# Adaptive-norm block with gated recurrence and top-6 mixture of experts

A Trainium2 kernel in raw Bass, and a series of changes to it. Each change is traced through the code, then its result is given.

The kernel first runs batch stages (modulation, gates and recurrence, projection, routing and shared experts), which also scatter each token's row to its six experts' regions of `xs`, and then works through 111 blocks of 128 rows. For each block, sync loads the rows, tensor transposes them, multiplies by the owning expert's up weights, transposes the activation in `turn_act` and multiplies by the down weights in `down_block`. Scalar makes rounded high parts and vector makes the remainders as low parts, so that float32r products keep extra precision. Block buffers such as `act_t`, `act_t_lo` and the PSUM banks `act_t_ps`, which are `pre[1]`, come in pairs indexed by `i % 2`. Counting semaphores such as `act_t_mm`, `act_t_hi_done`, `act_t_lo_done` and `y_mm` order the engines and guard each reuse.

## The inputs

The reference program's inputs, by name, type and shape:

~~~text
L0_attn_x: float32 [4, 512, 256]
L0_attn_W_in: float32 [256, 256]
L0_attn_W_gate: float32 [1024, 256]
L0_attn_b_gate: float32 [1024]
L0_attn_rms_w: float32 [64]
L0_attn_W_out: float32 [256, 256]
L0_ffn_gate_w: float32 [16, 256]
L0_ffn_w1: float32 [16, 352, 256]
L0_ffn_w2: float32 [16, 256, 176]
L0_ffn_shared_w1: float32 [704, 256]
L0_ffn_shared_w2: float32 [256, 352]
L0_c: float32 [4, 256]
L0_wmod: float32 [256, 1536]
~~~

## The kernel

This version passes the check below. Parts that the changes do not touch are left out, as marked.

~~~python
from contextlib import ExitStack
import numpy as np
import concourse.bass as bass
from concourse import mybir
F32 = mybir.dt.float32
F32R = mybir.dt.float32r
I32 = mybir.dt.int32
BF16 = mybir.dt.bfloat16
ALU = mybir.AluOpType
ACT = mybir.ActivationFunctionType
AX = mybir.AxisListType
P = 128
BATCH, SEQ, DIM = 4, 512, 256
HEADS, HEAD_DIM = 4, 64
EXPERTS, EXPERT_HIDDEN, TOP_K = 16, 176, 6
SHARED_HIDDEN = 352
LN_EPS, RMS_EPS, GATE_FLOOR = 1e-5, 1e-6, 0.25
KT = DIM // P
TT = SEQ // P
GATE_C, GATE_I, GATE_F, GATE_O = range(4)
REFERENCE_GATES = (3, 0, 1, 2)
HEADS_PER_TILE = P // HEAD_DIM
SHARED_SLOTS = -(-SHARED_HIDDEN // P)
ROUTED_SLOTS = EXPERTS * EXPERT_HIDDEN // P
SLOTS = SHARED_SLOTS + ROUTED_SLOTS
UP_COLS = KT * 2 * P
SLOT_COLS = UP_COLS + DIM
SHIFT_A, SCALE_A, GAIN_A, SHIFT_B, SCALE_B, GAIN_B = range(6)
MODS = 6
MAX8 = 8
BIG_PROB = 2.0
RSQRT_SEED = float(0x5F3759DF)
RSQRT_STEPS = 11
SHARED_COUNT = BATCH * SHARED_SLOTS
NORMS = KT * TT * HEADS_PER_TILE
PADDED = EXPERTS + MAX8 - TOP_K
TOKENS = BATCH * SEQ
REGION = TOKENS + P
DUMMY_ROW = EXPERTS * REGION
XS_ROWS = DUMMY_ROW + P
ID_COL = DIM
PROB_COL = DIM + 1
ROW_COLS = DIM + 1 + PADDED + 1
BLOCKS = (TOKENS * TOP_K + EXPERTS * (P - 1)) // P
REG_GROUP = 12
BLK_RING = 6
ID_RING = 8
HIDDEN_RING = 3
Y_RING = 4
ACCS = 3
SUM_RING = 4
PAD_GROUPS = 4
TAIL = P // 2
MAIN = EXPERT_HIDDEN - TAIL
EXPERT_UP = KT * 2 * EXPERT_HIDDEN
EXPERT_DOWN = 2 * DIM
UP_HI, UP_LO, DOWN_HI, DOWN_LO = 0, EXPERT_UP, 2 * EXPERT_UP, 2 * EXPERT_UP + EXPERT_DOWN
EXPERT_COLS = 2 * EXPERT_UP + 2 * EXPERT_DOWN
KEPT, ZONE_A, ZONE_B, ZONE_C = 4, 7, 9, 12
LATE_BLOCK = 4
WARM_UP = 12
def up_pieces():
    pieces = []
    for e in range(EXPERTS):
        at = 0
        while at < EXPERT_HIDDEN:
            row = e * EXPERT_HIDDEN + at
            n = min(EXPERT_HIDDEN - at, P - row % P)
            pieces.append((e, row // P, row % P, row % P + n, at))
            at += n
    return pieces
def down_pieces(e):
    pieces = []
    for tile, to, start, count in ((0, 0, 0, P), (1, 0, MAIN, TAIL), (1, TAIL, MAIN, TAIL)):
        at = 0
        while at < count:
            row = e * EXPERT_HIDDEN + start + at
            n = min(count - at, P - row % P)
            pieces.append((tile, to + at, to + at + n, row // P, row % P))
            at += n
    return pieces
UP_PIECES = up_pieces()
def gates(a):
    return [("split", a, 0), ("input_gates", a, 0), ("gated_input", a, 0), ("other_gates", a, 0), ("recurrence", a, 0),
            ("input_gates", a, 1), ("gated_input", a, 1), ("other_gates", a, 1)]
def cycle(a):
    b = a - 1
    stages = [
        ("load_wide", a), ("split", a, 0), ("ids", b), ("normed", b, 1),
        ("input_gates", a, 0), ("gated_input", a, 0), ("other_gates", a, 0), ("turn", b, 1), ("split", b, 1),
        ("recurrence", a, 0), ("input_gates", a, 1), ("logits", b), ("gated_input", a, 1), ("other_gates", a, 1),
        ("softmax", b), ("rows", b), ("recurrence", a, 1), ("select", b), ("shared_up", b, 0),
        ("mean_squares", a), ("shared_act", b, 0), ("rank", b), ("scatter", b), ("shared_up", b, 1),
        ("scale_w_out", a), ("spread", a), ("turn_spread", a), ("shared_act", b, 1),
# ... lines 95 to 111 left out
    def after(stage, *more):
        at = order.index(stage) + 1
        order[at:at] = more
# ... lines 115 to 126 left out
def adaln_program(nc, x_in, w_in, w_gate_t, b_gate, rms_w, w_out_t, router_t, shared_w, routed_w,
                  cond_t, w_mod, out):
    ctx = ExitStack()
    with ctx:
        def sb(name, shape, dt=F32, home=ctx):
            return home.enter_context(nc.sbuf_tensor(name, shape, dt))
        def sem(name):
            return ctx.enter_context(nc.semaphore(name))
        def bank(name):
            return ctx.enter_context(nc.psum_tensor(name, [P, SEQ], F32))
        mods_dram = nc.dram_tensor("mods_dram", [BATCH, 2 * DIM], F32, kind="Internal").ap()
        xs = nc.dram_tensor("xs", [XS_ROWS, ROW_COLS], F32, kind="Internal").ap()
        accs = [nc.dram_tensor(f"acc{i}", [REGION, DIM], F32, kind="Internal").ap() for i in range(ACCS)]
# ... lines 140 to 197 left out
        with ExitStack() as home:
# ... lines 199 to 213 left out
            NORM_KINDS = (("in", F32), ("seed", I32), ("y", I32), ("t", F32))
# ... lines 215 to 227 left out
            mask = [sb(f"mask{i}", [P, TT, EXPERTS], BF16, home) for i in range(2)]
            mask_sum = sb("mask_sum", [P, EXPERTS], F32, home)
            place = sb("place", [P, TT, EXPERTS], F32, home)
            place8 = sb("place8", [P, TT, MAX8], F32, home)
            place_at = [sb(f"place_at{i}", [P, TT, MAX8], I32, home) for i in range(2)]
        mod_rows = scratches[1].gate_o[0:BATCH, 0]
        gain_sign, gain_abs = (scratches[1].gate_f[0:BATCH, i] for i in range(2))
        with ExitStack() as home:
            acc_rows = [[sb(f"acc_rows{i}_{k}", [P, TT // 2, DIM], F32, home) for k in range(ACCS)]
                        for i in range(SUM_RING)]
        experts = sb("experts", [P, EXPERTS, EXPERT_COLS], F32R)
        y_rows = [sb(f"y_rows{i}", [P, DIM]) for i in range(Y_RING)]
        act_t = [sb(f"act_t{i}", [P, 2 * P], F32R) for i in range(2)]
        act_t_lo = [sb(f"act_t_lo{i}", [MAIN, P], F32R) for i in range(2)]
        h_t_hi = [sb(f"h_t_hi{i}", [P, DIM], F32R) for i in range(2)]
        h_t_lo = [sb(f"h_t_lo{i}", [P, DIM], F32R) for i in range(2)]
        block_act = [sb(f"block_act{i}", [P, EXPERT_HIDDEN]) for i in range(2)]
        matched = [sb(f"matched{i}", [P, EXPERTS]) for i in range(2)]
        weight_of = [sb(f"weight_of{i}", [P, 1]) for i in range(2)]
        row_ids = [sb(f"row_ids{i}", [P, 1], I32) for i in range(ID_RING)]
        pre = [[bank(f"pre{i}_{k}") for k in range(2)] for i in range(2)]
        gate_ps, up_ps = bank("gate_ps"), bank("up_ps")
        route_ps = [bank(f"route_ps{i}") for i in range(2)]
        combined_ps = [gate_ps, up_ps]
        mod_ps = route_ps[1][:, 0:4 * KT * BATCH]
        mod_rows_ps = pre[1][0][0:BATCH, :]
        h_t_ps, act_t_ps, both_ps, y_ps = pre[0], pre[1], [gate_ps, up_ps], route_ps
        def logits_ps(b):
            return route_ps[b % 2][:, 0:TT * EXPERTS]
        def rank_ps(b):
            return route_ps[b % 2][:, TT * EXPERTS:2 * TT * EXPERTS]
# ... lines 259 to 281 left out
        def pair(name):
            return [sem(f"{name}{p}") for p in range(2)]
# ... lines 284 to 306 left out
        h_t_mm, h_t_hi_done, h_t_lo_done, weight_done, id_done, both_mm, block_tanh, block_silu, block_act_done = (
            sem(n) for n in ("h_t_mm", "h_t_hi_done", "h_t_lo_done", "weight_done", "id_done", "both_mm", "block_tanh",
                             "block_silu", "block_act_done"))
        act_t_mm, act_t_hi_done, act_t_lo_done, y_mm, y_done = (sem(n) for n in (
            "act_t_mm", "act_t_hi_done", "act_t_lo_done", "y_mm", "y_done"))
        acc_sum0, acc_sum1, acc_scaled, out_ready = (sem(n) for n in (
            "acc_sum0", "acc_sum1", "acc_scaled", "out_ready"))
        MOD_STEPS, MOD_ROW_STEPS = 2, 6
        CONSTS = 11 + HEADS_PER_TILE
        CHUNKS = 2 * BATCH
        NORM_STEPS = 1 + RSQRT_STEPS
        SCATTERS = 16 * TT * TOP_K
        TABLE_STEPS = 14
        order = schedule()
        def up_part(e, at):
            return experts[:, e, at:at + EXPERT_UP]
        def down_part(e, at):
            return experts[:, e, at:at + EXPERT_DOWN]
        def up_raw(e):
            return expert_raw[e][:, UP_LO:UP_LO + EXPERT_UP]
        def down_raw(e):
            return expert_raw[e][:, DOWN_LO:DOWN_LO + EXPERT_DOWN]
        def pad_group(e):
            return e * PAD_GROUPS // EXPERTS
        def added_by(i):
            return 16 * (i // ACCS + 1)
        x_in_rows = x_in.rearrange("b (t p) d -> b p t d", p=P)
        out_rows = out.rearrange("b (t p) d -> b p t d", p=P)
        w_mod_rows = w_mod.rearrange("(k p) m -> p k m", p=P)
        w_gate_rows = w_gate_t.rearrange("(k p) m -> p k m", p=P)
        FIRST_MODS = (SCALE_A + 1) * DIM
        up_parts_of = {e: [piece[1:] for piece in UP_PIECES if piece[0] == e] for e in range(EXPERTS)}
        down_parts_of = {e: down_pieces(e) for e in range(EXPERTS)}
        def sync(e):
            def load_wide(b):
                if b >= 2:
                    e.wait_ge(w_scaled_done, b - 1)
                e.dma_start(scratches[b % 2].gain[:, :, :], mods_dram[b:b + 1, 0:DIM].rearrange(
                    "o (m d) -> o m d", d=DIM).broadcast_to([P, 1, DIM])).then_inc(gain_in[b % 2], 16)
            def store_mod_rows():
                e.wait_ge(mod_rows_made, MOD_ROW_STEPS)
                e.dma_start(mods_dram, mod_rows).then_inc(mods_stored, 16)
                e.wait_ge(mods_stored, 16)
                load_wide(0)
                e.dma_start(gain_b_wide[:, :, :], mods_dram[:, DIM:2 * DIM].rearrange(
                    "(o b) d -> o b d", o=1).broadcast_to([P, BATCH, DIM])).then_inc(gain_b_in, 16)
            def clear():
                e.wait_ge(zeroed, 2)
                e.wait_ge(consts_made, CONSTS)
                for acc in accs[1:]:
                    e.dma_start(acc.rearrange("(p t) d -> p t d", p=P), zero.rearrange(
                        "p (o d) -> p o d", o=1).broadcast_to([P, REGION // P, DIM])).then_inc(cleared, 16)
                e.dma_start(accs[0][TOKENS:REGION, :], zero).then_inc(cleared, 16)
                e.dma_start(xs[DUMMY_ROW:DUMMY_ROW + P, :], pad_rows[:, :]).then_inc(cleared, 16)
            def home_free(x):
                if x == 0:
                    e.wait_ge(combined, 2 * KT)
                    e.wait_ge(mod_rows_mm, 1)
                    e.wait_ge(mod_mm, 2)
                    e.wait_ge(shared_lo_done, SHARED_SLOTS)
                elif x == KEPT:
                    e.wait_ge(shared_up_mm, SHARED_SLOTS * (BATCH - 1))
                elif x == ZONE_A:
                    e.wait_ge(projected, 2 * BATCH)
                elif x == ZONE_B:
                    e.wait_ge(rows_mm, 2 * BATCH)
                    e.wait_ge(lo_done[1], KT * BATCH)
                    e.wait_ge(scattered[0], SCATTERS * BATCH // 2)
                elif x == ZONE_C:
                    e.wait_ge(shared_stored, 16 * BATCH)
            def load_expert(x):
                home_free(x)
                up = up_raw(x).rearrange("p (n c) -> p n c", n=2 * KT)
                for s, a, b, at in up_parts_of[x]:
                    e.dma_start(up[:, :, at:at + b - a], routed_w[:, s, 0:UP_COLS].rearrange(
                        "p (n c) -> p n c", n=2 * KT)[:, :, a:b]).then_inc(pair_in[x // 2], 16)
                for tile, a, b, s, row in down_parts_of[x]:
                    e.dma_start(expert_raw[x][a:b, DOWN_LO + tile * DIM:DOWN_LO + (tile + 1) * DIM],
                                routed_w[row:row + b - a, s, UP_COLS:SLOT_COLS]).then_inc(pair_in[x // 2], 16)
            def table():
                e.wait_ge(table_steps, 1)
                regs = [e.alloc_register(f"pad_at{i}") for i in range(EXPERTS)]
                e.load(regs, pad_at[0:1, :])
                for x in range(EXPERTS):
                    at = e.snap(regs[x], min_val=0, max_val=DUMMY_ROW - P)
                    e.dma_start(xs[bass.ds(at, P), :], pad_rows[:, :]).then_inc(pads_in[pad_group(x)], 16)
            e.dma_start(x_rows[0][:, :, :], x_in_rows[0]).then_inc(x_loaded[0], 16)
            e.dma_start(w_in_raw[:, :, :], w_in.rearrange("(k p) m -> p k m", p=P)).then_inc(w_in_in, 16)
            e.dma_start(w_gate_raw[:, :, 0:SEQ], w_gate_rows[:, :, 0:SEQ]).then_inc(w_gate_in[0], 16)
            e.dma_start(w_mod_raw[:, :, 0:FIRST_MODS], w_mod_rows[:, :, 0:FIRST_MODS]).then_inc(first_mods_in, 16)
# ... lines 397 to 415 left out
            for i in range(BLOCKS):
# ... lines 417 to 428 left out
                row = e.snap(regs[i // REG_GROUP % 2][i % REG_GROUP], min_val=0, max_val=DUMMY_ROW)
                e.dma_start(blk[i % BLK_RING][:, :], xs[bass.ds(row, P), :]).then_inc(blk_in[i % BLK_RING], 16)
                if i == BLK_RING - 1:
                    for x in range(ZONE_C, EXPERTS):
# ... lines 433 to 435 left out
            def load_sums(n):
                if n >= SUM_RING:
                    e.wait_ge(out_ready, n - SUM_RING + 1)
                for k in range(ACCS):
                    e.dma_start(acc_rows[n % SUM_RING][k][:, :, :], accs[k][n * SEQ // 2:(n + 1) * SEQ // 2, :].rearrange(
                        "(t p) d -> p t d", p=P)).then_inc(acc_in[n % SUM_RING], 16)
            for n in range(CHUNKS + SUM_RING):
                if n >= SUM_RING:
                    b, rows = (n - SUM_RING) // 2, slice((n - SUM_RING) % 2 * 2, (n - SUM_RING) % 2 * 2 + 2)
                    e.wait_ge(out_ready, n - SUM_RING + 1)
                    e.dma_start(out_rows[b][:, rows, :], x_rows[b][:, rows, :]).then_inc(out_stored, 16)
                if n < CHUNKS:
                    load_sums(n)
            e.wait_ge(out_stored, 16 * CHUNKS)
        def tensor(e):
            emptied = {}
            def wait_emptied(ps):
                if id(ps) in emptied:
                    e.wait_ge(*emptied[id(ps)])
            def split_products(dst, pairs, start=True, stop=True):
                n = 0
                for (a_hi, a_lo), (b_hi, b_lo) in pairs:
                    for a, b in ((a_hi, b_hi), (a_hi, b_lo), (a_lo, b_hi)):
                        n += 1
                        m = e.matmul(dst, a, b, start=start and n == 1, stop=stop and n == 3 * len(pairs))
                return m
            def warm_up(n):
                for _ in range(n):
                    e.matmul(gate_ps[:, 0:P], ident[:, :], ident[:, :], start=True, stop=True)
# ... lines 465 to 476 left out
            def mods(p):
# ... lines 478 to 480 left out
                for n in range(2 * KT):
                    for k in range(KT):
                        at = (2 * KT * p + n) * BATCH
                        m = e.matmul(mod_ps[:, at:at + BATCH], w_mod_raw[:, k, (first + n) * P:(first + n + 1) * P],
                                     cond_silu[:, k, :], start=k == 0, stop=k == KT - 1)
                m.then_inc(mod_mm, 1)
                emptied[id(route_ps[1])] = (mod_made, MOD_STEPS * p + 1)
            def make_mod_rows():
                e.wait_ge(other_mods_in, 16)
                for i, which in enumerate((GAIN_A, GAIN_B)):
                    for k in range(KT):
                        m = e.matmul(mod_rows_ps[:, i * DIM:(i + 1) * DIM], cond_silu[:, k, :],
                                     w_mod_raw[:, k, which * DIM:(which + 1) * DIM], start=k == 0, stop=k == KT - 1)
                m.then_inc(mod_rows_mm, 1)
                emptied[id(pre[1][0])] = (mod_rows_made, 1)
            def turn(b, p):
# ... lines 497 to 504 left out
            def gate(b, ps, which, k):
                cols, w = slice((which * KT + k) * P, (which * KT + k + 1) * P), scratches[b % 2]
                wait_emptied(ps)
                return split_products(ps[:, :], [
                    ((w_gates_hi[:, kk, cols], w_gates_lo[:, kk, cols]), (w.hi[:, kk, :], w.lo[:, kk, :]))
                    for kk in range(KT)])
# ... lines 511 to 518 left out
            def other_gates(b, k):
                banks = pre[b % 2]
                if b == 0 and k == 0:
                    e.wait_ge(gates_lo_done, 2 * KT)
                for i, which in enumerate((GATE_F, GATE_O)):
                    gate(b, banks[i], which, k).then_inc(other_gates_mm, 1)
                    emptied[id(banks[i])] = (other_gates_done, 4 * b + 2 * k + i + 1)
# ... lines 526 to 560 left out
            def logits(b):
# ... lines 562 to 570 left out
                m.then_inc(logits_mm, 1)
            def rows(b):
                w, banks = scratches[b % 2], pre[b % 2]
                for half in range(2):
# ... lines 575 to 582 left out
            def rank(b):
# ... lines 584 to 592 left out
                e.matmul(ps, ones[:, :], carry[:, b:b + 1, :].broadcast_to([P, TT, EXPERTS]),
                         start=False, stop=True).then_inc(rank_mm, 1)
                emptied[id(route_ps[b % 2])] = (place_done, b + 1)
            def shared_up(b, s):
# ... lines 597 to 601 left out
                for part, ps, done, emptier in ((0, gate_ps, shared_gate_mm, silu_done), (1, up_ps, shared_up_mm, act_done)):
                    wait_emptied(ps)
                    pairs = []
                    for k in range(KT):
                        cols = slice((2 * k + part) * P, (2 * k + part + 1) * P)
                        pairs.append(((shared_up_hi[:, s, cols], shared_up_lo[:, s, cols]),
                                      (w.hi[:, k, :], w.lo[:, k, :])))
                    split_products(ps[:, :], pairs).then_inc(done, 1)
                    emptied[id(ps)] = (emptier, n + 1)
            def shared_down(b, s):
# ... lines 612 to 625 left out
            def table():
                e.wait_ge(carried, BATCH)
                wait_emptied(route_ps[0])
                e.matmul(count_ps, ones[:, :], carry[:, BATCH, :], start=True, stop=True).then_inc(count_mm, 1)
                e.wait_ge(table_steps, TABLE_STEPS)
                for i in range(2):
                    m = e.matmul(table_ps[:, i * (BLOCKS + 1):(i + 1) * (BLOCKS + 1)], ones[:, :], spread_table[:, i, :],
                                 start=True, stop=True)
                m.then_inc(table_mm, 1)
                emptied[id(route_ps[0])] = (tables_made, 3)
# ... lines 636 to 645 left out
            def turn_block(i):
                ps = h_t_ps[i % 2]
                e.wait_ge(blk_in[i % BLK_RING], 16 * (i // BLK_RING + 1))
                if i < 2:
                    wait_emptied(ps)
                else:
                    e.wait_ge(h_t_lo_done, i - 1)
                for k in range(KT):
                    m = e.transpose(ps[:, k * P:(k + 1) * P], blk[i % BLK_RING][:, k * P:(k + 1) * P], ident[:, :])
                m.then_inc(h_t_mm, 1)
            def up_block(i):
# ... lines 657 to 669 left out
                e.wait_ge(h_t_lo_done, i + 1)
                split_products(ps[:, 0:2 * EXPERT_HIDDEN], [
                    ((h_t_hi[i % 2][:, k * P:(k + 1) * P], h_t_lo[i % 2][:, k * P:(k + 1) * P]),
                     tuple(experts[:, bass.ds(owners[i], 1), at + k * 2 * EXPERT_HIDDEN:at + (k + 1) * 2 * EXPERT_HIDDEN]
                           for at in (UP_HI, UP_LO))) for k in range(KT)]).then_inc(both_mm, 1)
            def turn_act(i):
                ps = act_t_ps[i % 2]
                if i < 2:
                    wait_emptied(ps)
                else:
                    e.wait_ge(act_t_lo_done, i - 1)
                e.wait_ge(block_act_done, i + 1)
                e.transpose(ps[:, 0:P], block_act[i % 2][:, 0:P], ident[:, :])
                e.transpose(ps[0:TAIL, P:2 * P], block_act[i % 2][:, MAIN:EXPERT_HIDDEN], ident[:, :]).then_inc(act_t_mm, 1)
            def down_block(i):
                ps, x = y_ps[i % 2], min(i, EXPERTS - 1)
                if i < EXPERTS:
                    e.wait_ge(expert_down_lo, x + 1)
                if i < 2:
                    wait_emptied(ps)
                else:
                    e.wait_ge(y_done, i - 1)
                e.wait_ge(act_t_lo_done, i + 1)
                main, main_lo, tail = act_t[i % 2][0:MAIN, 0:P], act_t_lo[i % 2][:, :], act_t[i % 2][:, P:2 * P]
                def down(rows, at):
                    return experts[0:rows, bass.ds(owners[i], 1), at:at + DIM]
                e.matmul(ps[:, 0:DIM], main, down(MAIN, DOWN_HI), start=True, stop=False)
                e.matmul(ps[:, 0:DIM], main, down(MAIN, DOWN_LO), start=False, stop=False)
                e.matmul(ps[:, 0:DIM], main_lo, down(MAIN, DOWN_HI), start=False, stop=False)
                e.matmul(ps[:, 0:DIM], tail, down(P, DOWN_HI + DIM), start=False, stop=False)
                e.matmul(ps[:, 0:DIM], tail[0:TAIL], down(TAIL, DOWN_LO + DIM), start=False, stop=True).then_inc(y_mm, 1)
            for i in range(BLOCKS + 3):
                if i < BLOCKS:
                    turn_block(i)
                if 0 <= i - 1 < BLOCKS:
                    up_block(i - 1)
                if 0 <= i - 2 < BLOCKS:
                    turn_act(i - 2)
                if i - 3 >= 0:
                    down_block(i - 3)
        def scalar(e):
            def combine_weights(half):
                cols = slice(half * SEQ, (half + 1) * SEQ)
                for k in range(KT):
                    e.wait_ge(combined, half * KT + k + 1)
                    e.copy(w_gates_hi[:, k, cols], combined_ps[k][:, :]).then_inc(gates_hi_done, 1)
            def normed(b, p):
                w = scratches[b % 2]
# ... lines 718 to 730 left out
            def turn(b, p):
# ... lines 732 to 740 left out
                for k in range(KT):
# ... lines 742 to 745 left out
                    e.activation(w.hi[:, k, :], banks[k][:, :], ACT.Identity, bias=shift,
                                 scale=scale).then_inc(hi_done[p], 1)
            def rows(b):
                if b >= 2:
                    e.wait_ge(scattered[b % 2], SCATTERS * (b // 2))
                for half in range(2):
                    e.wait_ge(rows_mm, 2 * b + half + 1)
                    e.copy(payload[b % 2][:, half * 2:half * 2 + 2, 0:DIM], pre[b % 2][half][:, :].rearrange(
                        "p (t d) -> p t d", d=DIM)).then_inc(payload_rows, 1)
# ... lines 755 to 780 left out
            def recurrence(b, k):
                w = scratches[b % 2]
                e.wait_ge(cell_done, KT * b + k + 1)
                e.activation(w.square[:, k, :], w.cell[:, k, :], ACT.Square).then_inc(square_done, 1)
            def cell_out(b):
                w = scratches[b % 2]
                for k in range(KT):
                    e.wait_ge(cell_normed, KT * b + k + 1)
                    e.activation(w.cell_tanh[:, k, :], w.cell[:, k, :], ACT.Tanh,
                                 scale=rms_scale[:, 0:1]).then_inc(cell_tanh_done, 1)
            def logits(b):
                e.wait_ge(shifted, b + 1)
                e.activation(exps[:, :, :], exps[:, :, :], ACT.Exp).then_inc(exps_done, 1)
            def split_shared(s):
                if s == 0:
                    e.wait_ge(shared_in, 32)
                e.copy(shared_up_hi[:, s, :], shared_raw[:, s, :]).then_inc(shared_hi_done, 1)
            def shared_act(b, s):
                n = b * SHARED_SLOTS + s
                e.wait_ge(shared_gate_mm, n + 1)
                if n >= HIDDEN_RING:
                    e.wait_ge(shared_down_mm, n - HIDDEN_RING + 1)
                e.activation(hidden[n % HIDDEN_RING][:, :], gate_ps[:, :], ACT.Tanh, scale=0.5).then_inc(tanh_done, 1)
# ... lines 804 to 813 left out
            def split_expert(x):
                e.wait_ge(pair_in[x // 2], 16 * sum(len(up_parts_of[y]) + len(down_parts_of[y]) for y in (x, x ^ 1)))
                e.copy(up_part(x, UP_HI), up_raw(x)).then_inc(expert_up_hi, 1)
                e.copy(down_part(x, DOWN_HI), down_raw(x)).then_inc(expert_down_hi, 1)
            e.dma_start(cond[:, :, :], cond_t.rearrange("(k p) b -> p k b", p=P)).then_inc(cond_in, 16)
            e.wait_ge(cond_in, 16)
# ... lines 820 to 827 left out
            def split_block(i):
                e.wait_ge(h_t_mm, i + 1)
                if i >= 2:
                    e.wait_ge(both_mm, i - 1)
                e.copy(h_t_hi[i % 2][:, :], h_t_ps[i % 2][:, 0:DIM]).then_inc(h_t_hi_done, 1)
                if i >= ID_RING:
                    e.wait_ge(added[(i - ID_RING) % ACCS], added_by(i - ID_RING))
                e.wait_ge(blk_in[i % BLK_RING], 16 * (i // BLK_RING + 1))
                e.copy(row_ids[i % ID_RING][:, :], blk[i % BLK_RING][:, ID_COL:ID_COL + 1].bitcast(I32)).then_inc(
                    id_done, 1)
            def tanh_block(i):
                e.wait_ge(both_mm, i + 1)
                if i >= 2:
                    e.wait_ge(act_t_mm, i - 1)
                e.activation(block_act[i % 2][:, :], both_ps[i % 2][:, 0:EXPERT_HIDDEN], ACT.Tanh,
                             scale=0.5).then_inc(block_tanh, 1)
            def split_act(i):
                e.wait_ge(act_t_mm, i + 1)
                if i >= 2:
                    e.wait_ge(y_mm, i - 1)
                e.copy(act_t[i % 2][0:MAIN, 0:P], act_t_ps[i % 2][0:MAIN, 0:P])
                e.copy(act_t[i % 2][0:TAIL, P:2 * P], act_t_ps[i % 2][0:TAIL, P:2 * P]).then_inc(act_t_hi_done, 1)
            def take_y(i):
                e.wait_ge(y_mm, i + 1)
                if i >= Y_RING:
                    e.wait_ge(added[(i - Y_RING) % ACCS], added_by(i - Y_RING))
                e.copy(y_rows[i % Y_RING][:, :], y_ps[i % 2][:, 0:DIM]).then_inc(y_done, 1)
            for i in range(BLOCKS + 3):
                if i < BLOCKS:
                    split_block(i)
                if 0 <= i - 1 < BLOCKS:
                    tanh_block(i - 1)
                if 0 <= i - 2 < BLOCKS:
                    split_act(i - 2)
# ... lines 862 to 866 left out
        def vector(e):
            between = [iter(())]
            def beat():
                next(between[0], None)
            def settle():
                for _ in between[0]:
                    pass
            def start_between(steps):
                settle()
                between[0] = steps
            def rsqrt(value, seed, y, tmp, done, count):
                yf = y.bitcast(F32)
                e.wait_ge(done, count)
                e.tensor_scalar(seed, value.bitcast(I32), 1, None, ALU.logical_shift_right).then_inc(done, 1)
                yield
                e.wait_ge(done, count + 1)
                e.tensor_scalar(y, seed, -1.0, RSQRT_SEED, ALU.mult, ALU.add).then_inc(done, 1)
                yield
# ... lines 885 to 897 left out
            def mods(p):
                e.wait_ge(mod_mm, p + 1)
                rows, at = mod[:, 2 * p:2 * p + 2], 2 * KT * BATCH * p
                e.tensor_scalar(rows, mod_ps[:, at:at + 2 * KT * BATCH].rearrange("p (m k b) -> p m k b", m=2, k=KT), 0.5,
# ... lines 902 to 904 left out
            def mod_rows_steps():
                done, sign, size = mod_rows_made, gain_sign, gain_abs
                e.wait_ge(mod_rows_mm, 1)
                e.tensor_scalar(mod_rows, mod_rows_ps, 0.5, None, ALU.mult).then_inc(done, 1)
                yield
# ... lines 910 to 924 left out
            def make_mod_rows():
                start_between(mod_rows_steps())
                settle()
            def combine_weights(half):
                cols = slice(half * SEQ, (half + 1) * SEQ)
                for k in range(KT):
                    e.wait_ge(gates_hi_done, half * KT + k + 1)
                    e.tensor_tensor(w_gates_lo[:, k, cols], combined_ps[k][:, :], w_gates_hi[:, k, cols].bitcast(F32),
                                    ALU.subtract).then_inc(gates_lo_done, 1)
                    beat()
            def make_half_bias():
                e.wait_ge(small_in, 16 * (1 + HEADS_PER_TILE))
                e.tensor_scalar(half_bias[:, :], gate_bias[:, :], 0.5, None, ALU.mult).then_inc(half_bias_made, 1)
# ... lines 938 to 968 left out
            def normed(b, p):
                if p == 1 or b < 2:
                    settle()
            def split(b, p):
                w = scratches[b % 2]
                for k in range(KT):
                    e.wait_ge(hi_done[p], KT * b + k + 1)
                    e.tensor_tensor(w.lo[:, k, :], w.h_full[:, k, :], w.hi[:, k, :].bitcast(F32),
                                    ALU.subtract).then_inc(lo_done[p], 1)
                    beat()
            def gated_input(b, k):
                w = scratches[b % 2]
                e.wait_ge(input_gates_done, 4 * b + 2 * k + 2)
                e.tensor_tensor(w.gate_i[:, k, :], w.gate_i[:, k, :], w.gate_c[:, k, :], ALU.mult).then_inc(
                    gated_input_done, 1)
                beat()
# ... lines 985 to 1001 left out
            def mean_squares(b):
                value, seed, y, tmp = (v[:, :] for v in rms_of[b % 2])
                settle()
                e.wait_ge(mean_mm, b + 1)
                e.tensor_scalar(value, pre[b % 2][0][:, 0:NORMS], RMS_EPS, None, ALU.add).then_inc(rms_steps, 1)
                start_between(rsqrt(value, seed, y, tmp, rms_steps, NORM_STEPS * b + 1))
            def spread(b):
                w = scratches[b % 2]
                settle()
                e.wait_ge(rms_steps, NORM_STEPS * (b + 1))
                inv = rms_of[b % 2][2][:, :].bitcast(F32).rearrange("p (n o) -> p n o", o=1)
                e.tensor_copy(w.inv_rms_heads, inv.broadcast_to([P, NORMS, HEAD_DIM])).then_inc(spread_done, 1)
# ... lines 1014 to 1028 left out
            def project(b):
                for half in range(2):
                    rows = x_rows[b][:, half * 2:half * 2 + 2, :].rearrange("p t d -> p (t d)")
                    e.wait_ge(projected, 2 * b + half + 1)
                    e.tensor_tensor(rows, rows, pre[b % 2][half][:, :], ALU.add).then_inc(residual_done, 1)
                    beat()
            def by_expert(v):
                return v.rearrange("p (t o) -> p t o", o=1).broadcast_to([P, TT, EXPERTS])
            def logits(b):
                scores = logits_ps(b).rearrange("p (t x) -> p t x", x=EXPERTS)
                e.wait_ge(logits_mm, b + 1)
                e.tensor_reduce(neg_max[:, :], scores, AX.X, ALU.max, negate=True).then_inc(neg_max_done, 1)
                beat()
                e.wait_ge(neg_max_done, b + 1)
# ... lines 1043 to 1106 left out
            def split_shared(s):
                e.wait_ge(shared_hi_done, s + 1)
                e.tensor_tensor(shared_up_lo[:, s, :], shared_raw[:, s, :], shared_up_hi[:, s, :].bitcast(F32),
                                ALU.subtract).then_inc(shared_lo_done, 1)
                beat()
            def table():
                done = table_steps
                settle()
                e.wait_ge(count_mm, 1)
                e.tensor_scalar(pad_at[:, :], count_ps, -1.0, None, ALU.add).then_inc(done, 1)
                e.tensor_tensor(count_f[:, :], count_ps, region_ends[:, :], ALU.subtract).then_inc(done, 1)
                e.wait_ge(done, 2)
                e.tensor_scalar(count_i[:, :], count_f[:, :], P - 1.0, None, ALU.add).then_inc(done, 1)
                e.wait_ge(done, 3)
                e.tensor_scalar(count_i[:, :], count_i[:, :], 7, None, ALU.logical_shift_right).then_inc(done, 1)
                e.wait_ge(done, 4)
                e.tensor_scalar(block_count[:, :], count_i[:, :], 1.0, None, ALU.max).then_inc(done, 1)
                e.wait_ge(done, 5)
                e.tensor_tensor_scan(block_ends[:, :], ones[:, 0:EXPERTS], block_count[:, :], 0.0, ALU.mult,
                                     ALU.add).then_inc(done, 1)
                e.wait_ge(done, 6)
                e.scalar_tensor_tensor(out=compared[:, 0, :], in0=block_ends[:, :], scalar=block_ids[:, 0:1],
                                       in1=ones[:, 0:EXPERTS], op0=ALU.is_le, op1=ALU.mult,
                                       accum_out=owner[:, :]).then_inc(done, 1)
                e.scalar_tensor_tensor(out=compared[:, 1, :], in0=block_ends[:, :], scalar=block_ids[:, 0:1],
                                       in1=block_count[:, :], op0=ALU.is_le, op1=ALU.mult,
                                       accum_out=blocks_before[:, :]).then_inc(done, 1)
                e.wait_ge(done, 8)
                e.tensor_scalar(blocks_before[:, :], blocks_before[:, :], block_ids[:, 0:1], -float(P), ALU.subtract,
                                ALU.mult).then_inc(done, 1)
                e.wait_ge(done, 9)
                e.scalar_tensor_tensor(out=block_row[:, :], in0=owner[:, :], scalar=float(REGION),
                                       in1=blocks_before[:, :], op0=ALU.mult, op1=ALU.add).then_inc(done, 1)
                e.tensor_scalar(block_owner[:, :], owner[:, :], EXPERTS - 1.0, None, ALU.min).then_inc(done, 1)
                e.wait_ge(done, 11)
                e.tensor_scalar(block_row[:, :], block_row[:, :], float(DUMMY_ROW), None, ALU.min).then_inc(done, 1)
                e.tensor_scalar(spread_table[:, 0, :], ident[:, 0:BLOCKS + 1], block_owner[:, 0:1], None,
                                ALU.mult).then_inc(done, 1)
                e.wait_ge(done, 13)
                e.tensor_scalar(spread_table[:, 1, :], ident[:, 0:BLOCKS + 1], block_row[:, 0:1], None,
                                ALU.mult).then_inc(done, 1)
                e.wait_ge(table_mm, 1)
                e.tensor_copy(row_table[:, :], table_ps[:, BLOCKS + 1:2 * (BLOCKS + 1)]).then_inc(tables_made, 1)
                e.tensor_copy(owner_table[:, :], table_ps[:, 0:BLOCKS + 1]).then_inc(tables_made, 1)
                e.tensor_copy(owner_wide[:, :], table_ps[:, 0:BLOCKS + 1]).then_inc(tables_made, 1)
            def split_expert(x):
                e.wait_ge(expert_up_hi, x + 1)
                e.tensor_tensor(up_part(x, UP_LO), up_raw(x), up_part(x, UP_HI).bitcast(F32),
                                ALU.subtract).then_inc(expert_up_lo, 1)
                beat()
                e.wait_ge(expert_down_hi, x + 1)
                e.tensor_tensor(down_part(x, DOWN_LO), down_raw(x),
                                down_part(x, DOWN_HI).bitcast(F32), ALU.subtract).then_inc(expert_down_lo, 1)
                beat()
            e.wait_ge(cond_tanh_done, 1)
# ... lines 1162 to 1173 left out
            def split_block(i):
                e.wait_ge(h_t_hi_done, i + 1)
                if i >= 2:
                    e.wait_ge(both_mm, i - 1)
                e.tensor_tensor(h_t_lo[i % 2][:, :], h_t_ps[i % 2][:, 0:DIM], h_t_hi[i % 2][:, :].bitcast(F32),
                                ALU.subtract).then_inc(h_t_lo_done, 1)
            def weigh_block(i):
                if i >= 2:
# ... lines 1182 to 1187 left out
                                       op1=ALU.mult, accum_out=weight_of[i % 2][:, :]).then_inc(weight_done, 1)
            def act_block(i):
                buf, ps = block_act[i % 2], both_ps[i % 2]
                e.wait_ge(block_tanh, i + 1)
                e.scalar_tensor_tensor(out=buf[:, :], in0=buf[:, :], scalar=1.0, in1=ps[:, 0:EXPERT_HIDDEN],
                                       op0=ALU.add, op1=ALU.mult).then_inc(block_silu, 1)
                e.wait_ge(block_silu, i + 1)
                e.wait_ge(weight_done, i + 1)
                e.scalar_tensor_tensor(out=buf[:, :], in0=buf[:, :], scalar=weight_of[i % 2][:, 0:1],
                                       in1=ps[:, EXPERT_HIDDEN:2 * EXPERT_HIDDEN], op0=ALU.mult,
                                       op1=ALU.mult).then_inc(block_act_done, 1)
            def split_act(i):
                e.wait_ge(act_t_hi_done, i + 1)
                if i >= 2:
                    e.wait_ge(y_mm, i - 1)
                e.tensor_tensor(act_t_lo[i % 2][:, :], act_t_ps[i % 2][0:MAIN, 0:P],
                                act_t[i % 2][0:MAIN, 0:P].bitcast(F32), ALU.subtract)
                e.tensor_tensor(act_t[i % 2][TAIL:P, P:2 * P], act_t_ps[i % 2][0:TAIL, P:2 * P],
                                act_t[i % 2][0:TAIL, P:2 * P].bitcast(F32), ALU.subtract).then_inc(act_t_lo_done, 1)
            for i in range(BLOCKS + 2):
                if i < BLOCKS:
                    split_block(i)
                    weigh_block(i)
                if 0 <= i - 1 < BLOCKS:
                    act_block(i - 1)
                if i - 2 >= 0:
                    split_act(i - 2)
                x = ZONE_C + (i - LATE_BLOCK) // 2
                if i >= LATE_BLOCK and i % 2 == 0 and x < EXPERTS:
                    split_expert(x)
            e.wait_ge(gain_b_in, 16)
            for n in range(CHUNKS):
# ... lines 1220 to 1228 left out
                e.wait_ge(acc_scaled, n + 1)
                e.tensor_tensor(x_rows[b][:, rows, :], x_rows[b][:, rows, :], first, ALU.add).then_inc(out_ready, 1)
        def gpsimd(e):
            def ids(b):
                if b >= 2:
                    e.wait_ge(scattered[b % 2], SCATTERS * (b // 2))
                e.iota(payload[b % 2][:, :, ID_COL:ID_COL + 1].bitcast(I32), [[P, TT], [0, 1]], base=b * SEQ,
                       channel_multiplier=1).then_inc(ids_done, 1)
            def scatter(b):
# ... lines 1238 to 1240 left out
                for t in range(TT):
                    for n in range(TOP_K):
                        e.indirect_dma_start(xs, bass.IndirectOffsetOnAxis(ap=place_at[b % 2][:, t, n:n + 1], axis=0),
                                             payload[b % 2][:, t, :], None).then_inc(scattered[b % 2], 16)
            e.memset(ident[:, :], 0.0).then_inc(zeroed, 1)
            e.memset(zero, 0.0).then_inc(zeroed, 1)
            e.memset(head_mean[:, :], 0.0).then_inc(zeroed, 1)
# ... lines 1248 to 1264 left out
            e.iota(expert_ids[:, :], [[1, EXPERTS]], base=0, channel_multiplier=0,
                   allow_small_or_imprecise_dtypes=True).then_inc(consts_made, 1)
            e.iota(region_ends[:, :], [[REGION, EXPERTS]], base=1, channel_multiplier=0,
                   allow_small_or_imprecise_dtypes=True).then_inc(consts_made, 1)
            e.iota(block_ids[:, :], [[0, 1]], base=0, channel_multiplier=1,
                   allow_small_or_imprecise_dtypes=True).then_inc(consts_made, 1)
            e.memset(half_of[:, :], 0.5).then_inc(consts_made, 1)
            e.memset(ones_16[:, :], 1.0).then_inc(consts_made, 1)
# ... lines 1273 to 1293 left out
        block.gpsimd(gpsimd)
def slot_weights(gate, up, down):
    rows = gate.shape[0]
    slots = -(-rows // P)
# ... lines 1298 to 1307 left out
def kernel(**inputs):
# ... lines 1309 to 1331 left out
    args = [nc.dram_tensor(n, v.shape, mybir.dt.from_np(v.dtype), kind="ExternalInput").ap()
            for n, v in arrays.items()]
    args.append(nc.dram_tensor("out", (BATCH, SEQ, DIM), F32, kind="ExternalOutput").ap())
# ... lines 1335 to 1337 left out
~~~

## The check

Each version is built for the chip and then run in the instruction-level simulator with its race detector on. The run must end, and the outputs must be finite and agree with the reference within bounds. A version can fail by a data race (a PSUM bank conflict among them), a semaphore race, a deadlock, NaN or inf, wrong values, a read of memory that it has not written, or a refusal by the build. The simulator fills memory that was never written with NaN and refuses most reads of bytes that still belong to an earlier tile.

## Change 1, to the kernel above

~~~diff
--- before.py
+++ after.py
@@ -845,8 +845,7 @@
                 e.wait_ge(act_t_mm, i + 1)
                 if i >= 2:
                     e.wait_ge(y_mm, i - 1)
-                e.copy(act_t[i % 2][0:MAIN, 0:P], act_t_ps[i % 2][0:MAIN, 0:P])
-                e.copy(act_t[i % 2][0:TAIL, P:2 * P], act_t_ps[i % 2][0:TAIL, P:2 * P]).then_inc(act_t_hi_done, 1)
+                e.copy(act_t[i % 2][:, :], act_t_ps[i % 2][:, 0:2 * P]).then_inc(act_t_hi_done, 1)
             def take_y(i):
                 e.wait_ge(y_mm, i + 1)
                 if i >= Y_RING:
~~~

The change replaces scalar's two partial copies in split_act with one copy of act_t_ps[:, 0:2 * P] into the whole of act_t, with one increment of act_t_hi_done. Two things are to be checked: whether act_t_ps[TAIL:P, P:2 * P] has been written by the time the copy reads it, and whether vector's write to act_t[TAIL:P, P:2 * P] always lands after the copy and before down_block reads it.

`turn_act` transposes 128 columns into `ps[:, 0:P]` and 64 columns into `ps[0:TAIL, P:2 * P]`, so block i leaves partitions 64 to 127 of the second 128 columns alone. `act_t_ps` is `pre[1]`. For an odd batch `other_gates` runs `split_products(ps[:, :], ...)` on both its banks, all 128 partitions and 512 columns, and `wait_emptied(ps)` in the first two `turn_act` calls waits out such earlier contents. The copy therefore reads stale bytes there, but written ones.

The copy puts those stale values into `act_t[TAIL:P, P:2 * P]` and then raises `act_t_hi_done`. Vector waits for `i + 1`, and its second subtraction reads only partitions 0 to 63 and overwrites all 64 upper ones before raising `act_t_lo_done`, for which `down_block` waits at `i + 1`. No matmul sees the stale part.

On reuse, the copy waits for `y_mm` at `i - 1`, the last matmul of block i - 2 on this buffer. `turn_act` waits for `act_t_lo_done` at `i - 1`, so the bank is free too.

Verdict: it passes the check.

Result: the version passed the check.

## Change 2, to the kernel above

This one passes the check and is taken as given; a later change starts from it.

~~~diff
--- before.py
+++ after.py
@@ -380,8 +380,8 @@
                 for s, a, b, at in up_parts_of[x]:
                     e.dma_start(up[:, :, at:at + b - a], routed_w[:, s, 0:UP_COLS].rearrange(
                         "p (n c) -> p n c", n=2 * KT)[:, :, a:b]).then_inc(pair_in[x // 2], 16)
-                for tile, a, b, s, row in down_parts_of[x]:
-                    e.dma_start(expert_raw[x][a:b, DOWN_LO + tile * DIM:DOWN_LO + (tile + 1) * DIM],
+                for half, a, b, s, row in down_parts_of[x]:
+                    e.dma_start(expert_raw[x][a:b, DOWN_LO + half * DIM:DOWN_LO + (half + 1) * DIM],
                                 routed_w[row:row + b - a, s, UP_COLS:SLOT_COLS]).then_inc(pair_in[x // 2], 16)
             def table():
                 e.wait_ge(table_steps, 1)
~~~

## Change 3, to the kernel above

~~~diff
--- before.py
+++ after.py
@@ -845,7 +845,7 @@
                 e.wait_ge(act_t_mm, i + 1)
                 if i >= 2:
                     e.wait_ge(y_mm, i - 1)
-                e.copy(act_t[i % 2][0:MAIN, 0:P], act_t_ps[i % 2][0:MAIN, 0:P])
+                e.copy(act_t[i % 2][0:MAIN, 0:P], act_t_ps[i % 2][0:MAIN, 0:P]).then_inc(act_t_hi_done, 1)
                 e.copy(act_t[i % 2][0:TAIL, P:2 * P], act_t_ps[i % 2][0:TAIL, P:2 * P]).then_inc(act_t_hi_done, 1)
             def take_y(i):
                 e.wait_ge(y_mm, i + 1)
@@ -1197,11 +1197,12 @@
                                        in1=ps[:, EXPERT_HIDDEN:2 * EXPERT_HIDDEN], op0=ALU.mult,
                                        op1=ALU.mult).then_inc(block_act_done, 1)
             def split_act(i):
-                e.wait_ge(act_t_hi_done, i + 1)
+                e.wait_ge(act_t_hi_done, 2 * i + 1)
                 if i >= 2:
                     e.wait_ge(y_mm, i - 1)
                 e.tensor_tensor(act_t_lo[i % 2][:, :], act_t_ps[i % 2][0:MAIN, 0:P],
                                 act_t[i % 2][0:MAIN, 0:P].bitcast(F32), ALU.subtract)
+                e.wait_ge(act_t_hi_done, 2 * i + 2)
                 e.tensor_tensor(act_t[i % 2][TAIL:P, P:2 * P], act_t_ps[i % 2][0:TAIL, P:2 * P],
                                 act_t[i % 2][0:TAIL, P:2 * P].bitcast(F32), ALU.subtract).then_inc(act_t_lo_done, 1)
             for i in range(BLOCKS + 2):
~~~

The change makes each of scalar's two copies in split_act increment act_t_hi_done, and vector's split_act wait separately before each subtraction. Two things are to be checked: whether a count of 2 * i + 1 or 2 * i + 2 in act_t_hi_done proves that exactly the copy each subtraction needs has finished, and whether scalar's second copy and vector's first subtraction can use the act_t_ps bank without conflict.

Scalar now raises `act_t_hi_done` twice per block, so earlier blocks contribute 2 * i. ScalarE's queue is strict FIFO, as the Trainium skill's PSUM page states, so a count of `2 * i + 1` means that the first copy of block i has finished, and `2 * i + 2` the second. As data dependences both waits are right: the first subtraction needs `act_t[i % 2][0:MAIN, 0:P]`, the second `act_t[i % 2][0:TAIL, P:2 * P]`.

Each `bank(name)` is `[P, SEQ]` of F32, 512 * 4 = 2048 bytes, one whole bank. For block 0 scalar's second copy reads `act_t_ps[0][0:TAIL, P:2 * P]`, partitions 0 to 63 of `pre[1][0]`. Vector's first subtraction reads `act_t_ps[0][0:MAIN, 0:P]`, partitions 0 to 111 of the same bank. It is released at count 1, before the second copy need have finished, and the wait for 2 stands behind it. Quadrants 0 and 1 are shared and nothing orders the two reads.

The PSUM page says that even two reads collide on one bank and quadrant, whatever the columns, so this race harms the chip as well.

Verdict: it fails with a data race.

Result: the version failed with a data race.

~~~text
PsumBankConflict: PSUM bank conflict (core 0): DVE READ(pre1_0) and the earlier Activation READ(pre1_0) both use PSUM bank 2, partitions 0-31, and nothing orders them: the earlier instruction is Activation instruction #199 and engine DVE is only synchronized with Activation instructions through #198. Two engines may not access one 2048-byte PSUM bank within the same 32-partition quadrant at the same time, reads included and whether or not their bytes overlap (here partitions 0-63 on Activation and 0-111 on DVE): the bank is one single-ported RAM per partition and the hardware does not arbitrate. On trn2 the NEFF runs to completion and NRT reports TRAINIUM_NC_ERROR_TYPE_PSUM_COLLISION (NRT_EXEC_COMPLETED_WITH_ERR, code 1004), a colliding read can return corrupted data and a colliding Activation or DVE write is mostly dropped; measured for every pairing of a PE write, an Activation read or write and a DVE read or write in one block, clean across quadrants and across banks. Order the two with a semaphore wait, or put them on different banks. (neuron-cc's scheduler fences such pairs, in a pass concourse does not run; Tile serializes the accesses to each PSUM bank.)
[cut]
~~~

## Change 4, on top of change 1

This one passes the check and is taken as given; a later change starts from it.

~~~diff
--- before.py
+++ after.py
@@ -1201,8 +1201,9 @@
                     e.wait_ge(y_mm, i - 1)
                 e.tensor_tensor(act_t_lo[i % 2][:, :], act_t_ps[i % 2][0:MAIN, 0:P],
                                 act_t[i % 2][0:MAIN, 0:P].bitcast(F32), ALU.subtract)
-                e.tensor_tensor(act_t[i % 2][TAIL:P, P:2 * P], act_t_ps[i % 2][0:TAIL, P:2 * P],
-                                act_t[i % 2][0:TAIL, P:2 * P].bitcast(F32), ALU.subtract).then_inc(act_t_lo_done, 1)
+                low = act_t[i % 2][TAIL:P, P:2 * P]
+                e.tensor_tensor(low, act_t_ps[i % 2][TAIL:P, P:2 * P], low.bitcast(F32),
+                                ALU.subtract).then_inc(act_t_lo_done, 1)
             for i in range(BLOCKS + 2):
                 if i < BLOCKS:
                     split_block(i)
~~~

## Change 5, on top of change 2

~~~diff
--- before.py
+++ after.py
@@ -50,8 +50,7 @@
 ACCS = 3
 SUM_RING = 4
 PAD_GROUPS = 4
-TAIL = P // 2
-MAIN = EXPERT_HIDDEN - TAIL
+HALF = EXPERT_HIDDEN // 2
 EXPERT_UP = KT * 2 * EXPERT_HIDDEN
 EXPERT_DOWN = 2 * DIM
 UP_HI, UP_LO, DOWN_HI, DOWN_LO = 0, EXPERT_UP, 2 * EXPERT_UP, 2 * EXPERT_UP + EXPERT_DOWN
@@ -71,12 +70,12 @@
     return pieces
 def down_pieces(e):
     pieces = []
-    for tile, to, start, count in ((0, 0, 0, P), (1, 0, MAIN, TAIL), (1, TAIL, MAIN, TAIL)):
+    for half in range(2):
         at = 0
-        while at < count:
-            row = e * EXPERT_HIDDEN + start + at
-            n = min(count - at, P - row % P)
-            pieces.append((tile, to + at, to + at + n, row // P, row % P))
+        while at < HALF:
+            row = e * EXPERT_HIDDEN + half * HALF + at
+            n = min(HALF - at, P - row % P)
+            pieces.append((half, at, at + n, row // P, row % P))
             at += n
     return pieces
 UP_PIECES = up_pieces()
@@ -237,8 +236,8 @@
                         for i in range(SUM_RING)]
         experts = sb("experts", [P, EXPERTS, EXPERT_COLS], F32R)
         y_rows = [sb(f"y_rows{i}", [P, DIM]) for i in range(Y_RING)]
-        act_t = [sb(f"act_t{i}", [P, 2 * P], F32R) for i in range(2)]
-        act_t_lo = [sb(f"act_t_lo{i}", [MAIN, P], F32R) for i in range(2)]
+        act_t_hi = [sb(f"act_t_hi{i}", [HALF, 2 * P], F32R) for i in range(2)]
+        act_t_lo = [sb(f"act_t_lo{i}", [HALF, 2 * P], F32R) for i in range(2)]
         h_t_hi = [sb(f"h_t_hi{i}", [P, DIM], F32R) for i in range(2)]
         h_t_lo = [sb(f"h_t_lo{i}", [P, DIM], F32R) for i in range(2)]
         block_act = [sb(f"block_act{i}", [P, EXPERT_HIDDEN]) for i in range(2)]
@@ -321,11 +320,11 @@
         def up_part(e, at):
             return experts[:, e, at:at + EXPERT_UP]
         def down_part(e, at):
-            return experts[:, e, at:at + EXPERT_DOWN]
+            return experts[0:HALF, e, at:at + EXPERT_DOWN]
         def up_raw(e):
             return expert_raw[e][:, UP_LO:UP_LO + EXPERT_UP]
         def down_raw(e):
-            return expert_raw[e][:, DOWN_LO:DOWN_LO + EXPERT_DOWN]
+            return expert_raw[e][0:HALF, DOWN_LO:DOWN_LO + EXPERT_DOWN]
         def pad_group(e):
             return e * PAD_GROUPS // EXPERTS
         def added_by(i):
@@ -679,8 +678,10 @@
                 else:
                     e.wait_ge(act_t_lo_done, i - 1)
                 e.wait_ge(block_act_done, i + 1)
-                e.transpose(ps[:, 0:P], block_act[i % 2][:, 0:P], ident[:, :])
-                e.transpose(ps[0:TAIL, P:2 * P], block_act[i % 2][:, MAIN:EXPERT_HIDDEN], ident[:, :]).then_inc(act_t_mm, 1)
+                for half in range(2):
+                    m = e.transpose(ps[0:HALF, half * P:(half + 1) * P],
+                                    block_act[i % 2][:, half * HALF:(half + 1) * HALF], ident[:, :])
+                m.then_inc(act_t_mm, 1)
             def down_block(i):
                 ps, x = y_ps[i % 2], min(i, EXPERTS - 1)
                 if i < EXPERTS:
@@ -690,14 +691,10 @@
                 else:
                     e.wait_ge(y_done, i - 1)
                 e.wait_ge(act_t_lo_done, i + 1)
-                main, main_lo, tail = act_t[i % 2][0:MAIN, 0:P], act_t_lo[i % 2][:, :], act_t[i % 2][:, P:2 * P]
-                def down(rows, at):
-                    return experts[0:rows, bass.ds(owners[i], 1), at:at + DIM]
-                e.matmul(ps[:, 0:DIM], main, down(MAIN, DOWN_HI), start=True, stop=False)
-                e.matmul(ps[:, 0:DIM], main, down(MAIN, DOWN_LO), start=False, stop=False)
-                e.matmul(ps[:, 0:DIM], main_lo, down(MAIN, DOWN_HI), start=False, stop=False)
-                e.matmul(ps[:, 0:DIM], tail, down(P, DOWN_HI + DIM), start=False, stop=False)
-                e.matmul(ps[:, 0:DIM], tail[0:TAIL], down(TAIL, DOWN_LO + DIM), start=False, stop=True).then_inc(y_mm, 1)
+                split_products(ps[:, 0:DIM], [
+                    ((act_t_hi[i % 2][:, half * P:(half + 1) * P], act_t_lo[i % 2][:, half * P:(half + 1) * P]),
+                     tuple(experts[0:HALF, bass.ds(owners[i], 1), at + half * DIM:at + (half + 1) * DIM]
+                           for at in (DOWN_HI, DOWN_LO))) for half in range(2)]).then_inc(y_mm, 1)
             for i in range(BLOCKS + 3):
                 if i < BLOCKS:
                     turn_block(i)
@@ -845,8 +842,7 @@
                 e.wait_ge(act_t_mm, i + 1)
                 if i >= 2:
                     e.wait_ge(y_mm, i - 1)
-                e.copy(act_t[i % 2][0:MAIN, 0:P], act_t_ps[i % 2][0:MAIN, 0:P])
-                e.copy(act_t[i % 2][0:TAIL, P:2 * P], act_t_ps[i % 2][0:TAIL, P:2 * P]).then_inc(act_t_hi_done, 1)
+                e.copy(act_t_hi[i % 2][:, :], act_t_ps[i % 2][0:HALF, 0:2 * P]).then_inc(act_t_hi_done, 1)
             def take_y(i):
                 e.wait_ge(y_mm, i + 1)
                 if i >= Y_RING:
@@ -1200,10 +1196,8 @@
                 e.wait_ge(act_t_hi_done, i + 1)
                 if i >= 2:
                     e.wait_ge(y_mm, i - 1)
-                e.tensor_tensor(act_t_lo[i % 2][:, :], act_t_ps[i % 2][0:MAIN, 0:P],
-                                act_t[i % 2][0:MAIN, 0:P].bitcast(F32), ALU.subtract)
-                e.tensor_tensor(act_t[i % 2][TAIL:P, P:2 * P], act_t_ps[i % 2][0:TAIL, P:2 * P],
-                                act_t[i % 2][0:TAIL, P:2 * P].bitcast(F32), ALU.subtract).then_inc(act_t_lo_done, 1)
+                e.tensor_tensor(act_t_lo[i % 2][:, :], act_t_ps[i % 2][0:HALF, 0:2 * P],
+                                act_t_hi[i % 2][:, :].bitcast(F32), ALU.subtract).then_inc(act_t_lo_done, 1)
             for i in range(BLOCKS + 2):
                 if i < BLOCKS:
                     split_block(i)
~~~

The change splits each expert's hidden rows into two halves of HALF rows and runs the down product through split_products on act_t_hi and act_t_lo. Two things are to be checked: whether down_pieces lays each half's weights on the partitions and columns that down_block pairs with that half's activations, and whether the single increments of act_t_hi_done and act_t_lo_done cover both halves for every reader.

`HALF` is 88, and `down_pieces` puts hidden row `half * HALF + j` on partition j. For expert 0, half 1 starts at row 88: 40 rows of slot 0 go to partitions 0 to 39, then 48 rows of slot 1 to partitions 40 to 87. `load_expert` places them at column `DOWN_LO + half * DIM`, and `down_part` and `down_raw` both take `0:HALF`. `turn_act` transposes `block_act` columns `half * HALF` onward into `ps[0:HALF, half * P:(half + 1) * P]`, so its partition j is the same hidden row. `down_block` pairs `half * P` with `at + half * DIM`; six matmuls accumulate all 176 rows.

`act_t_mm` rises on the second transpose, and matmuls complete in program order. Scalar's one copy and vector's one subtraction each span `[0:HALF, 0:2 * P]`, both halves. Vector waits for `act_t_hi_done` at `i + 1`, so `act_t_lo_done` at `i + 1` vouches for both operands in `down_block`.

`split_products` returns its last matmul, which raises `y_mm`. Both writers wait for `i - 1` there, and `turn_act` for `act_t_lo_done` at `i - 1`, so buffers and bank are free.

Verdict: it passes the check.

Result: the version passed the check.

## Change 6, on top of change 4

~~~diff
--- before.py
+++ after.py
@@ -845,7 +845,8 @@
                 e.wait_ge(act_t_mm, i + 1)
                 if i >= 2:
                     e.wait_ge(y_mm, i - 1)
-                e.copy(act_t[i % 2][:, :], act_t_ps[i % 2][:, 0:2 * P]).then_inc(act_t_hi_done, 1)
+                e.copy(act_t[i % 2][0:MAIN, 0:P], act_t_ps[i % 2][0:MAIN, 0:P])
+                e.copy(act_t[i % 2][0:TAIL, P:2 * P], act_t_ps[i % 2][0:TAIL, P:2 * P]).then_inc(act_t_hi_done, 1)
             def take_y(i):
                 e.wait_ge(y_mm, i + 1)
                 if i >= Y_RING:
~~~

The change splits scalar's copy in split_act into two, one to act_t[0:MAIN, 0:P] and one to act_t[0:TAIL, P:2 * P], the latter incrementing act_t_hi_done. Two things are to be checked: whether act_t[TAIL:P, P:2 * P] holds block i's rounded tail when vector's split_act reads it as low, and whether act_t_ps[TAIL:P, P:2 * P] holds the matching unrounded tail.

Scalar's two copies write `act_t[i % 2][0:MAIN, 0:P]` and `act_t[i % 2][0:TAIL, P:2 * P]`. In columns 128 to 255 they fill partitions 0 to 63 only, where the single copy of the version it starts from filled all 128. Vector's `low` is `act_t[i % 2][TAIL:P, P:2 * P]`, partitions 64 to 127 of those columns. In `split_act` the one instruction left that writes them is the second subtraction, and it takes `low.bitcast(F32)` as an input. For block 0 vector passes `act_t_hi_done` at 1, makes `act_t_lo`, and then reads `low` in `act_t[0]` before it has ever been filled. The wait orders the engines correctly, but there is no rounded tail behind it.

The PSUM operand is a second fault, which the version it starts from has as well. `turn_act` writes the tail to `ps[0:TAIL, P:2 * P]`, so `act_t_ps[TAIL:P, P:2 * P]` holds old values from the batch stages, where `other_gates`, for one, wrote the whole bank through `ps[:, :]`. That read is of written bytes and could only show up in the outputs, so the unwritten `act_t` operand stops the run first. A chip would take leftover SBUF bytes into the product.

Verdict: it reads memory that it has not written, or goes out of bounds.

Result: the version read memory that it had not written, or went out of bounds.

~~~text
RuntimeError: Attempt to read data for sbuf tensor act_t0 (id: 157) accessed memory that's uninitialized
~~~

## Change 7, on top of change 5

~~~diff
--- before.py
+++ after.py
@@ -360,8 +360,7 @@
             def home_free(x):
                 if x == 0:
                     e.wait_ge(combined, 2 * KT)
-                    e.wait_ge(mod_rows_mm, 1)
-                    e.wait_ge(mod_mm, 2)
+                    e.wait_ge(mod_rows_mm, 2)
                     e.wait_ge(shared_lo_done, SHARED_SLOTS)
                 elif x == KEPT:
                     e.wait_ge(shared_up_mm, SHARED_SLOTS * (BATCH - 1))
~~~

The change replaces the waits on mod_rows_mm at 1 and mod_mm at 2 in home_free(0) with one wait on mod_rows_mm at 2. Two things are to be checked: whether mod_rows_mm reaches 2 by the time sync needs it, and whether every matmul of mods has finished reading its operands before load_expert writes over their memory.

Tensor's `make_mod_rows` runs four matmuls over `GAIN_A` and `GAIN_B`, and `m.then_inc(mod_rows_mm, 1)` stands after both loops, so the pass adds 1. The function takes no index, and its consumers count one pass: vector's `mod_rows_steps` waits for `mod_rows_mm` at 1 and `store_mod_rows` stores the rows once. The two increments per kernel belong to `mod_mm`, which `mods(p)` raises for each p. `mod_rows_mm` stays at 1, and sync stops in `home_free(0)`.

Whether `mods` has finished reading does not come into play, because no DMA of `load_expert(0)` is issued behind that wait.

Scalar's `split_expert(0)` needs `pair_in[0]` at 16 times the pieces of experts 0 and 1. Each of these two has 2 up and 3 down pieces, so the wait is for 160. Expert 0's five, worth 80, never come. Scalar does not raise `expert_up_hi`, for which vector waits at 1, so vector does not raise `expert_down_lo`, which `down_block(0)` needs at 1. Sync waits for an increment that none of these engines has left to give, and the run cannot end.

Verdict: it deadlocks.

Result: the version deadlocked.

~~~text
DeadlockException: Deadlock detected!
simulate(): machine quiescent with 46 timeline(s) still parked — deadlock:
  core 0 I-10706: parked on SemWait { wait: SyncWait { sync_type: semaphore, id: 119, ant_name: Some("pair_in0"), wait_mode: sem_ge_imm, wait_value: Some(160), wait_reg: None }, receive_overhead_ns: 8 }
  core 0 I-10707: parked on DeviceAcquire { device: Engine { engine: Activation, component: WAIT_STAGE }, role: OTHER, parts: DeviceParts { mask: 65535, mode: 0 } }
  core 0 I-10709: parked on DeviceAcquire { device: Engine { engine: Activation, component: WAIT_STAGE }, role: OTHER, parts: DeviceParts { mask: 65535, mode: 0 } }
  core 0 I-10711: parked on DeviceAcquire { device: Engine { engine: Activation, component: WAIT_STAGE }, role: OTHER, parts: DeviceParts { mask: 65535, mode: 0 } }
[cut]
~~~
